# A change to a kernel

A Trainium2 kernel in raw Bass. Each change is traced through the code before it is run; then its result is given, and at the end why.

## The inputs

From the reference program:

~~~python
kernel_name = 'mk_adj_resnorm_d4_adj_256_d4dc5c'
~~~

The reference program's inputs, by name, type and shape:

~~~text
x: float32 [4096, 256]
adj: float32 [4096, 4096]
L0_gnn_Wqkv: float32 [256, 768]
L0_gnn_bqkv: float32 [768]
L0_gnn_Wout: float32 [256, 256]
L0_gnn_bout: float32 [256]
L0_gnn_graph_bias: float32 [1, 1, 1]
L1_gnn_W: float32 [256, 256]
L1_gnn_a: float32 [512]
L2_gnn_W: float32 [256, 256]
L2_gnn_b: float32 [256]
L3_gnn_W: float32 [256, 256]
~~~

## The kernel

This version passes the check below. Parts that the changes do not touch are left out, as marked.

~~~python
from contextlib import ExitStack
import concourse.bass as bass
from concourse import mybir
F32 = mybir.dt.float32
F32R = mybir.dt.float32r
BF16 = mybir.dt.bfloat16
ALU = mybir.AluOpType
ACT = mybir.ActivationFunctionType
AX = mybir.AxisListType
P = 128
N = 4096
D = 256
H = 4
HD = D // H
NT = N // P
DH = D // P
BANK = 512
# ... lines 18 to 31 left out
def first_and_rest(eng, count, body):
    body(0)
    with eng.Fori(1, count) as i:
        body(i)
class Space:
    def __init__(self, nc, ctx, phase):
        self.nc, self.ctx, self.phase = nc, ctx, phase
    def sb(self, name, shape, dtype=F32):
        return self.ctx.enter_context(self.nc.sbuf_tensor(f"{self.phase}_{name}", shape, dtype))
    def ps(self, name, shape=(P, BANK)):
        return self.ctx.enter_context(self.nc.psum_tensor(f"{self.phase}_{name}", list(shape), F32))
    def sem(self, name):
        return self.nc.alloc_semaphore(f"{self.phase}_{name}")
# ... lines 45 to 51 left out
class LayerNorm:
# ... lines 53 to 84 left out
    def normalise(self, dve, y, turn):
        dve.wait_ge(self.rstd_done, turn + 1)
        for t in range(self.tiles):
            dve.tensor_scalar(y[:, t, :], y[:, t, :], self.mean_var[:, t, 0:1], self.rstd[:, t:t + 1],
                              ALU.subtract, ALU.mult).then_inc(self.norm_done, 1)
# ... lines 90 to 95 left out
def layer0_attention(nc, shared, x, adj, Wqkv, bqkv, Wout, bout, graph_bias, v_heads, value_stored, x1, x1_stored, adjT):
    CT = 2
    CN = CT * P
    CHUNKS = N // CN
    PIECE = 1024
    PIECES = N // PIECE
    BEATS = CT * PIECES
    GROUP = NT // BEATS
# ... lines 104 to 107 left out
    HALF_TILES = NT // 2
    PT_SLOTS = 4
# ... lines 110 to 116 left out
    RUNS = N // RUN
# ... lines 118 to 126 left out
    BLOCK = BLOCK_TILES * P
    LATE_BLOCKS = 8
    SET_BLOCKS = N // P
    ROW_BLOCKS = SET_BLOCKS - LATE_BLOCKS
    WHOLE_SETS = 2
    BLOCKS = WHOLE_SETS * LATE_BLOCKS + NT // BLOCK_TILES * ROW_BLOCKS
    BLOCK_PLACES = 4
# ... lines 134 to 142 left out
    CHUNK_BLOCKS = sum(BLOCKS_AT.values())
# ... lines 144 to 146 left out
    with ExitStack() as ctx:
        sp = Space(nc, ctx, "at")
        kT = sp.sb("kT", [P, H, N], F32R)
        masked = sp.sb("masked", [P, MASKS, HALF], BF16)
        probs = sp.sb("probs", [P, BLOCK_PLACES * BLOCK + PLACES * CT * PIECE])
        bias = sp.sb("bias", [P, CT, N])
# ... lines 153 to 158 left out
        values = sp.sb("values", [P, TWINS, NT // TWINS, HD])
        pT = sp.sb("pT", [P, PT_SLOTS, GROUP * CN])
# ... lines 161 to 172 left out
        first = probs[:, 0:BLOCK_PLACES * BLOCK + 3 * CT * PIECE]
# ... lines 174 to 176 left out
        def in_first(at, *dims):
# ... lines 178 to 181 left out
            return first[:, at:at + size].rearrange(f"p ({' '.join(names)}) -> p {' '.join(names)}",
# ... lines 183 to 188 left out
        bk = first[:, 7680:7682]
        v_out = pT[:, 0:2, :].rearrange("p k (t d) -> p k t d", t=RUN_TILES)
# ... lines 191 to 221 left out
        pT_ready = sp.sem("pT_ready")
# ... lines 223 to 241 left out
        def half_at(c, i, e):
            t, pp = piece_at(i)
            g = 2 * i + e if c == 0 else 2 * BEATS + 2 * (len(NARROW) * (c - 1) + NARROW.index(i)) + e
# ... lines 245 to 247 left out
        def x_loads(c, first):
            return 16 * (2 * c + 1) if c == 0 or not first else 16 * 2 * c
# ... lines 250 to 253 left out
        def blocks_in(c, side, r):
            before = sum(n for slot, n in BLOCKS_AT.items() if slot < (side, r))
            first = CHUNK_BLOCKS * c + before
            return [b for b in range(first, first + BLOCKS_AT.get((side, r), 0)) if b < BLOCKS]
# ... lines 258 to 273 left out
        def halves(e):
            return slice(e * HD, (e + 1) * HD), slice((1 - e) * HD, (2 - e) * HD)
# ... lines 276 to 279 left out
        def sync_program(sync, early):
# ... lines 281 to 297 left out
            def store_block(b):
# ... lines 299 to 301 left out
                for g in range(SQUARES):
                    at = g * BLOCK_TILES * SQUARE
                    sync.dma_start(to[:, rows * (N // SET) + n * P // SET, k:k + BLOCK_KEYS, at:at + BLOCK_TILES * SQUARE],
# ... lines 305 to 349 left out
            def body(c, last):
                for h, half, side, j0 in sides():
                    for r in range(SIDE):
# ... lines 353 to 355 left out
                        elif side:
                            store_turned(c, side - 1, SIDE - 1)
                        elif c:
                            store_turned(c - 1, SIDES - 1, SIDE - 1)
                        if last:
                            early(sync, at)
# ... lines 362 to 400 left out
        def tensor_program(pe, early):
# ... lines 402 to 439 left out
            def make_scores(c, h, i, place=score_bank, unread=0, turned_out=0):
# ... lines 441 to 446 left out
                if turned_out:
                    pe.wait_ge(pT_ready, turned_out)
                else:
                    wait(pe, score_read, BEATS * u + i - unread)
                for bank in range(PIECE // BANK):
                    at = slice(bank * BANK, (bank + 1) * BANK)
                    col = pp * PIECE + bank * BANK
                    for part in range(2):
                        last = pe.matmul(place[:, at], q[:, q_place(h), part, t * P:(t + 1) * P],
                                         kT[:, h, col:col + BANK], start=part == 0, stop=part == 1)
                last.then_inc(score_made, 1)
            def turn_probs(s, j, place, place_read, place_copied):
                wait(pe, score_read, min(place_read, BEATS * UNITS))
                wait(pe, pT_ready, place_copied)
# ... lines 461 to 468 left out
            def aggregate(c, h, q):
# ... lines 470 to 473 left out
                pe.wait_ge(pT_ready, BEATS * s + 2 * (q + 1))
                for a in range(2 * GROUP):
                    side, slot = a % 2, (2 * q + a // GROUP) % PT_SLOTS
                    last = pe.matmul(o_bank[side * HD:(side + 1) * HD, 0:CN], values[:, q, a, :],
                                     pT[:, slot, a % GROUP * CN:(a % GROUP + 1) * CN], start=q == 0 and a < 2,
# ... lines 479 to 541 left out
            early(pe)
            pe.wait_ge(acc_ready, UNITS - 1)
            project(UNITS - 1, H - 1)
        def scalar_program(act):
            def keep_run(u):
                act.wait_ge(run_turned, u + 1)
                wait(act, value_made, 2 * (u - 1))
                act.activation(run_xT[:, u % 2, :], turn_bank[0][:], ACT.Copy).then_inc(run_kept, 1)
            def keep_keys(u, pair):
                act.wait_ge(key_made, 2 * u + pair + 1)
                for e in range(2):
                    rows = slice(e * HD, (e + 1) * HD)
# ... lines 554 to 556 left out
            def keep_xT(c):
                act.wait_ge(x_turned, c + 1)
                wait(act, q_made, H // 2 * c)
                act.activation(xT[:].rearrange("p a n -> p (a n)"), mixed_bank[:], ACT.Copy).then_inc(xT_ready, 1)
# ... lines 561 to 578 left out
            def keep_pT(s, j, place, first):
                act.wait_ge(turned, BEATS * s + j + 1)
                wait(act, aggregated, TWINS * s + j // 2 - 1)
                if first and j < 2:
                    for k in range(2):
                        act.wait_ge(value_stored[k], 16 * H * RUNS // 2)
                act.activation(pT[:, j % PT_SLOTS, :], place[:], ACT.Copy).then_inc(pT_ready, 1)
            def keep_oT(s):
                act.wait_ge(aggregated, TWINS * (s + 1))
                wait(act, projected, s)
                act.activation(oT[:], o_bank[:, 0:CN], ACT.Copy).then_inc(oT_ready, 1)
# ... lines 590 to 635 left out
        def vector_program(dve, early):
            def split_keys(u, pair):
                dve.wait_ge(key_hi, H * u + 2 * (pair + 1))
                for e in range(2):
                    rows, others = slice(e * HD, (e + 1) * HD), slice((1 - e) * HD, (2 - e) * HD)
                    at = slice(u * RUN, (u + 1) * RUN)
                    dve.scalar_tensor_tensor(out=kT[others, 2 * pair + e, at],
                                             in0=turn_bank[1][rows, pair * BANK:(pair + 1) * BANK],
                                             scalar=bk[rows, pair:pair + 1], in1=kT[rows, 2 * pair + e, at].bitcast(F32),
                                             op0=ALU.add, op1=ALU.subtract).then_inc(key_lo, 1)
# ... lines 646 to 681 left out
            def finish_q(c, h, e):
# ... lines 683 to 686 left out
                dve.scalar_tensor_tensor(out=q[rows, place, 1, :], in0=mixed_bank[rows, 0:CN], scalar=bias_row,
                                         in1=q[rows, place, 0, :].bitcast(F32), op0=ALU.add, op1=ALU.subtract)
                dve.tensor_scalar(q[others, place, 0, :], mixed_bank[rows, 0:CN], bias_row, None, ALU.add)\
                   .then_inc(q_lo, 1)
            def read_scores(c, h, i, place=score_bank):
# ... lines 692 to 699 left out
                elif h == 0:
                    dve.wait_ge(mask_used, half_at(c, i, 1)[0] + 1)
                at = slice(pp * PIECE, (pp + 1) * PIECE)
# ... lines 703 to 761 left out
            def body(c, last):
                for h, half, side, j0 in sides():
# ... lines 764 to 767 left out
                    for r in range(SIDE):
# ... lines 769 to 794 left out
                        if last:
                            early(dve, SIDE * side + r)
# ... lines 797 to 803 left out
def graph_layers(nc, shared, x1, adj, W1, a1, W2, b2, W3, x2, x3, out, adjT, x2_stored, x3_stored, out_stored):
    CT = 4
    CN = CT * P
    CHUNKS = N // CN
    PAIRS = NT // 2
    QUARTERS = 4
    QC = N // QUARTERS
    QP = PAIRS // QUARTERS
    ITEMS = QUARTERS * CT
    ALL = ITEMS * CHUNKS
    LEAD = ITEMS + CT
# ... lines 815 to 817 left out
    SQUARE = 32
    SQUARES = P // SQUARE
    PT_RING = 2
    KEPT = 4
    SETS = NT // KEPT
    RUNS = 2 * CHUNKS
    Y_LOAD = 5
    XS_RING = 4
    BLOCK_KEYS = P // SQUARE
    LATE_BLOCKS = 8
# ... lines 828 to 833 stand in the diff
    stored = [x2_stored, x3_stored, out_stored]
    def in_order(layer, c, k, t_first):
        if layer == 0:
            return t_first[:, c * CT + k, :]
        rows = (x2, x3)[layer - 1].rearrange("(s k q j) d -> s k j q d", k=KEPT, q=SQUARES, j=SQUARE)
        return rows[c, k]
    def parts_of(layer):
        return KEPT if layer < 2 else 1
    with ExitStack() as ctx:
# ... lines 843 to 858 stand in the diff
                size *= dim
            names = "abcd"[:len(dims)]
            sizes = {name: dim for name, dim in zip(names, dims)}
            return tensor[:, at:at + size].rearrange(f"p ({' '.join(names)}) -> p {' '.join(names)}", **sizes)
        weight = view(weights, 0, 2, QUARTERS, CT, QC)
# ... lines 864 to 869 stand in the diff
        turned_squares = early[:, 4096:4096 + 2 * CN].rearrange("p (b k t i) -> p b k t i", b=2, k=BLOCK_KEYS, t=CT)
        v_xT = view(weights, HALF_BIG + 3 * CT * QC, XT_RING, DH * CN)
        w_rows = view(dst_row, 3 * D, DH, D)
        a_rows = view(dst_row, (3 + DH) * D, 2, D)
        junk = dst_row[:, 7 * D:8 * D]
        wa_wide = view(dst_row, N - DH * P, DH, P)
        wa_dst = dst_row[:, N - DH * P - DH:N - DH * P]
        wa_src = dst_row[:, N - DH * P - 2 * DH:N - DH * P - DH]
        first_rows = view(dst_row, N - DH * P - 2 * DH - DVE_ROWS, DVE_ROWS // CT, CT)
# ... lines 879 to 885 stand in the diff
        row_sum = sp.sb("row_sum", [P, NT])
        no_row = sp.sb("no_row", [P, NT])
        row_safe = sp.sb("row_safe", [P, NT])
        half_power = sp.sb("half_power", [P, NT])
        inv_deg = [sp.sb(f"inv_deg{i}", [P, NT]) for i in (2, 3)]
        row_scale = [sp.sb(f"row_scale{i}", [P, NT]) for i in (2, 3)]
        max_part = sp.sb("max_part", [P, CT, QUARTERS + 1])
        max_dst = sp.sb("max_dst", [P, CT])
        max_sum = sp.sb("max_sum", [P, CT])
        max_leaky = sp.sb("max_leaky", [P, CT])
        shift = sp.sb("shift", [P, CT])
        sum_part = sp.sb("sum_part", [P, CT, QUARTERS])
# ... lines 898 to 901 left out
        pair_bank = [quad[:, 2 * i:2 * i + 2, :].rearrange("p a b -> p (a b)") for i in range(2)]
        four = sp.ps("four", (P, CT, BANK))
        upper = [four[:, i, :] for i in range(CT)]
        out_bank1 = [[upper[0], upper[1]], [upper[2], upper[3]]]
# ... lines 906 to 909 left out
        weights_loaded, w_in_loaded, late_loaded = sp.sem("weights_loaded"), sp.sem("w_in_loaded"), sp.sem("late_loaded")
# ... lines 911 to 915 left out
        wh_made, wh_kept, wh_read = sp.sem("wh_made"), sp.sem("wh_kept"), sp.sem("wh_read")
        dst_made, dst_ready = sp.sem("dst_made"), sp.sem("dst_ready")
        adj_loaded = [sp.sem(f"adj_loaded{i}") for i in range(2 * QUARTERS)]
        row_added, row_added_dve, row_steps = sp.sem("row_added"), sp.sem("row_added_dve"), sp.sem("row_steps")
        degree_steps = sp.sem("degree_steps")
        masked_dve, masked_pool = sp.sem("masked_dve"), sp.sem("masked_pool")
        edges_dve, edges_pool = sp.sem("edges_dve"), sp.sem("edges_pool")
        max_read, max_steps, shift_ready = sp.sem("max_read"), sp.sem("max_steps"), sp.sem("shift_ready")
        logit_ready, weight_ready = sp.sem("logit_ready"), sp.sem("weight_ready")
        sum_ready, inv_ready = sp.sem("sum_ready"), sp.sem("inv_ready")
        turned1, pT_ready, multiplied1 = sp.sem("turned1"), sp.sem("pT_ready"), sp.sem("multiplied1")
        out_back = sp.sem("out_back")
        tiles_loaded = [sp.sem(f"tiles_loaded{n}") for n in range(SETS)]
# ... lines 929 to 934 stand in the diff
        rows_hi_ready, rows_lo_ready = sp.sem("rows_hi_ready"), sp.sem("rows_lo_ready")
# ... lines 936 to 941 stand in the diff
            return e // ITEMS, e % ITEMS // CT, e % CT
        def by_pool(e):
            return e % 2 == 1 and e > DVE_ROWS and e != ITEMS - 1
        def corner_of(e):
            c, n, t = item(e)
            return c * CN % QC + t * P if n == c * CN // QC else None
        def masks_of(pool, e):
            return sum(by_pool(k) == pool for k in range(e + 1))
        def corners_of(pool, e):
# ... lines 951 to 989 left out
        def rows_at(r, pair):
            table = {0: LATE_TILES_2, CHUNKS - 1: TILES_IN_2, CHUNKS: LATE_TILES_3}.get(r, {})
            return [NT * (r > 0) + m for m in table.get(pair, ())]
        def load_x(sync, first, last, loaded):
            sync.wait_ge(shared.x1_stored, 16 * (last // 2))
            sync.dma_start(x_tile(first, last - first), old_tiles[0][:, first:last, :]).then_inc(v_loaded[loaded], 16)
        def load_first_adj(sync, n):
            sync.dma_start(weight[:, 0, n, :, :], adj_tiles[:, 0:CT, n * QC:(n + 1) * QC]).then_inc(adj_loaded[n], 16)
        def load_second_adj(sync, n):
            sync.dma_start(weight[:, 1, n, :, :], adj_tiles[:, CT:2 * CT, n * QC:(n + 1) * QC])\
                .then_inc(adj_loaded[QUARTERS + n], 16)
        def early_sync(sync, at):
# ... lines 1002 to 1013 left out
            if at == 25:
                sync.wait_ge(shared.turned, shared.turned_but_one)
                load_x(sync, 16, 30, 1)
                load_first_adj(sync, 3)
                for stored, blocks in zip(shared.block_stored, shared.blocks_stored):
                    sync.wait_ge(stored, blocks)
                load_second_adj(sync, 0)
            if at == 28:
                sync.wait_ge(shared.aggregated, shared.quarters - 2)
# ... lines 1023 to 1031 stand in the diff
                b = LATE_BLOCKS * (c + 1 - WHOLE_SETS) + k
                n = N // P - LATE_BLOCKS + k
                sync.wait_ge(late_turned, b + 1)
                to = adjT.rearrange("j (s k r) -> j s k r", k=CN // SQUARE, r=CN)
                at = n * BLOCK_KEYS % (CN // SQUARE)
                for g in range(SQUARES):
                    rows = slice(g * CT * SQUARE, (g + 1) * CT * SQUARE)
                    sync.dma_start(to[:, (c + 1) * (N // CN) + n * P // CN, at:at + BLOCK_KEYS, rows],
                                   turned_squares[g * SQUARE:(g + 1) * SQUARE, b % 2, :, :, :].rearrange("j k t i -> j k (t i)"))\
                        .then_inc(late_stored[b % 2], 16)
# ... lines 1042 to 1047 stand in the diff
                for q in range(SQUARES):
                    sync.dma_start(tiles[q * SQUARE:(q + 1) * SQUARE, n, :], kept[q, :, SETS * (r % CHUNKS) + n, :])\
                        .then_inc(tiles_loaded[n], 16)
            def load_y(layer, c):
                if layer == 0 and c == 0:
                    sync.wait_ge(turned1, 1)
                elif c == 0:
                    sync.wait_ge(stored[layer - 1], 16 * KEPT * CHUNKS)
                else:
                    sync.wait_ge(stored[layer], 16 * parts_of(layer) * c)
                for k in range(KEPT):
                    to = y[:, k, :] if layer == 0 else y[k * SQUARE:(k + 1) * SQUARE, :, :]
                    sync.dma_start(to, in_order(layer, c, k, old_tiles[layer])).then_inc(y_loaded, 16)
            def load_row_tile(layer, m):
                k = NT * (layer - 1) + m
                wait(sync, rows_lo_ready, k - XS_RING + 1)
                sync.wait_ge(stored[layer - 1], 16 * KEPT * (m // CT + 1))
                sync.dma_start(xs[:, k % XS_RING, :], old_tiles[layer][:, m, :]).then_inc(xs_loaded[k % XS_RING], 16)
            sync.wait_ge(shared.aggregated, shared.quarters)
            sync.dma_start(w_in, w2_rows).then_inc(w_in_loaded, 16)
            sync.wait_ge(shared.turned, shared.beats)
            load_adj(1, 2)
# ... lines 1070 to 1076 stand in the diff
                    if n == QUARTERS - 1:
                        load_y(0, c)
                    if c + 2 < CHUNKS:
                        load_adj(c + 2, n)
                    if n == 0 and c + 1 >= WHOLE_SETS:
                        for k in range(LATE_BLOCKS):
                            store_late(c, k)
            for stored_late in late_stored:
                sync.wait_ge(stored_late, 16 * SQUARES * LATE_BLOCKS * (CHUNKS - WHOLE_SETS) // 2)
            for m in range(13):
                load_row_tile(1, m)
            load_set(0, 0)
            load_set(0, 1)
            for m in range(13, 24):
                load_row_tile(1, m)
            load_set(0, 2)
            load_set(0, 3)
            for m in range(24, 28):
                load_row_tile(1, m)
# ... lines 1096 to 1101 stand in the diff
                    if c == 0 and n == Y_LOAD - 1:
                        for m in range(28, 32):
                            load_row_tile(layer, m)
                    if r == CHUNKS - 1:
                        for m in range(4 * n, 4 * n + 4) if n < 6 else range(24, 28) if n == SETS - 1 else ():
                            load_row_tile(2, m)
                    if n == (SETS - 1 if r == CHUNKS - 1 else Y_LOAD):
                        load_y(layer, c)
                    if r + 1 < RUNS:
                        load_set(r + 1, n)
            for t in range(CT):
                sync.wait_ge(ln.norm_done, CT * (3 * CHUNKS - 1) + t + 1)
                sync.dma_start(new_tiles[2][:, NT - CT + t, :], y[:, t, :]).then_inc(last_stored, 16)
            sync.wait_ge(last_stored, 16 * CT)
            sync.wait_ge(out_stored, 16 * (CHUNKS - 1))
        def gpsimd_program(pool):
# ... lines 1118 to 1132 left out
            def degrees():
                pool.wait_ge(row_steps, 3)
                pool.wait_ge(degree_steps, 1)
                pool.tensor_tensor(inv_deg[0][:], row_safe[:], half_power[:], ALU.pow).then_inc(degree_steps, 1)
                pool.tensor_tensor(inv_deg[1][:], row_sum[:], half_power[:], ALU.pow).then_inc(degree_steps, 1)
                pool.wait_ge(degree_steps, 3)
                pool.tensor_tensor(inv_deg[0][:], inv_deg[0][:], no_row[:], ALU.subtract).then_inc(degree_steps, 1)
                pool.wait_ge(degree_steps, 4)
                for scale, inv in zip(row_scale, inv_deg):
                    for q in range(SQUARES):
                        for k in range(KEPT):
                            pool.tensor_copy(scale[q * SQUARE:(q + 1) * SQUARE, :].rearrange("p (s k) -> p s k", k=KEPT)[:, :, k],
                                             inv[k * SQUARE:(k + 1) * SQUARE, :].rearrange("p (s q) -> p s q", q=SQUARES)[:, :, q])\
                                .then_inc(degree_steps, 1)
            for e in range(DVE_ROWS, LEAD):
                masks(e)
            for c in range(CHUNKS):
                for pair in range(PAIRS):
                    if c and pair == 6:
                        ln.power(pool, c - 1)
# ... lines 1153 to 1160 stand in the diff
                    store(C)
        def turn_x(pe, u):
            pe.wait_ge(v_loaded[u // 4], 16)
            if u == CHUNKS - 1:
                pe.wait_ge(v_loaded[2], 16)
            wait(pe, v_ready, u)
            for half in range(DH):
                for t in range(CT):
                    last = pe.transpose(upper[half][:, t * P:(t + 1) * P],
# ... lines 1170 to 1173 left out
        def tensor_program(pe):
# ... lines 1175 to 1218 left out
            def turn_pair(c, pair):
                g = PAIRS * c + pair
                if pair % QP == 0:
                    pe.wait_ge(weight_ready, ITEMS * c + CT * (pair // QP + 1))
                if g < 2:
                    pe.wait_ge(wh_read, CHUNKS)
                wait(pe, pT_ready, g - 1)
                for part in range(2):
                    col = (pair % QP * 2 + part) * P
                    for t in range(CT):
                        last = pe.transpose(pair_bank[g % 2][:, part * CN + t * P:part * CN + (t + 1) * P],
                                            weight[:, c % 2, pair // QP, t, col:col + P], ident[:])
                last.then_inc(turned1, 1)
            def multiply_pair(c, pair):
                g = PAIRS * c + pair
                pe.wait_ge(pT_ready, g + 1)
                if pair == 0:
                    if c == 0:
                        pe.wait_ge(v_ready, CHUNKS)
                    if c == 1:
# ... lines 1239 to 1244 stand in the diff
                        last = pe.matmul(out_bank1[c % 2][half], wh[:, m * D + half * P:m * D + (half + 1) * P],
                                         pT[:, g % PT_RING, part * CN:(part + 1) * CN], start=m == 0, stop=m == NT - 1)
                last.then_inc(multiplied1, 1)
            def back(c):
                for half in range(DH):
                    pe.wait_ge(outT_ready[half], c + 1)
                for t in range(CT):
                    for half in range(DH):
                        at = t % 2 * D + half * P
                        last = pe.transpose(out_bank1[c % 2][t // 2][:, at:at + P], outT[:, half, t * P:(t + 1) * P],
                                            ident[:])
                last.then_inc(out_back, 1)
            def project(r):
                C = CHUNKS + r
                for half in range(DH):
                    pe.wait_ge(outT_ready[half], C + 1)
                if r == CHUNKS:
                    pe.wait_ge(late_loaded, 16 * LATE_LOADS)
                pe.wait_ge(y_ready, C)
                w = w2 if r < CHUNKS else w3
# ... lines 1265 to 1273 left out
            def multiply_split(r, pair):
                g = PAIRS * r + pair
# ... lines 1276 to 1278 left out
                if c == 0:
                    pe.wait_ge(rows_lo_ready, NT * (layer - 1) + 2 * pair + 2)
                if pair == 0:
                    if r < 2:
                        pe.wait_ge(pT_ready, PAIRS * CHUNKS - 1 + r)
# ... lines 1284 to 1286 left out
                for part in range(2):
# ... lines 1288 to 1290 left out
                    first, final = m == 0, m == NT - 1
                    for half in range(DH):
                        at = slice(m * D + half * P, m * D + (half + 1) * P)
                        pe.matmul(out_bank3[r % 2][half], rows_hi[:, at], block_hi, start=first, stop=False)
# ... lines 1295 to 1297 left out
            for c in range(CHUNKS):
                for pair in range(PAIRS):
# ... lines 1300 to 1302 left out
                    elif c:
                        multiply_pair(c - 1, PAIRS - 1)
                    if pair == 2 and c:
                        back(c - 1)
            multiply_pair(CHUNKS - 1, PAIRS - 1)
            for r in range(RUNS):
                for pair in range(PAIRS):
# ... lines 1310 to 1316 left out
        def keep_out(eng, copy, half, C):
            if C < CHUNKS:
                eng.wait_ge(multiplied1, PAIRS * (C + 1))
                wait(eng, out_back, C)
                bank = out_bank1[C % 2][half]
            else:
                r = C - CHUNKS
                eng.wait_ge(multiplied3, PAIRS * (r + 1))
                eng.wait_ge(projected if r else out_back, r if r else CHUNKS)
                bank = out_bank3[r % 2][half]
            if C < CHUNKS:
                copy(outT[:, half, :], bank).then_inc(outT_ready[half], 1)
            else:
                copy(outT[:, half, :].rearrange("p (t g i) -> p g t i", t=CT, g=SQUARES),
                     bank.rearrange("p (g t i) -> p g t i", t=CT, g=SQUARES)).then_inc(outT_ready[half], 1)
        def scalar_program(act):
            def copy(out_, in_):
                return act.activation(out_, in_, ACT.Copy)
            def add_rows(e):
# ... lines 1336 to 1338 left out
                if t == 0:
                    act.wait_ge(adj_loaded[c % 2 * QUARTERS + n], 16 * (c // 2 + 1))
                if c >= WHOLE_SETS and n == QUARTERS - 1 and t == 0:
                    act.wait_ge(late_turned, LATE_BLOCKS * (c + 1 - WHOLE_SETS))
                part = weight[:, c % 2, n, t, :]
                act.activation(part, part, ACT.Copy, accum_out=row_part[:, c * CT + t, n:n + 1]).then_inc(row_added, 1)
            def exponential(e):
                c, n, t = item(e)
                if n == 0 and t == 0:
                    act.wait_ge(shift_ready, c + 1)
                    wait(act, inv_ready, c)
                act.wait_ge(logit_ready, e + 1)
                part = weight[:, c % 2, n, t, :]
                act.activation(part, part, ACT.Exp, bias=shift[:, t:t + 1], scale=1.0 - SLOPE,
                               accum_out=sum_part[:, t, n:n + 1]).then_inc(weight_ready, 1)
            def keep_pT(c, pair):
# ... lines 1355 to 1361 stand in the diff
                    act.wait_ge(degree_steps, 4 + 2 * SQUARES * KEPT)
# ... lines 1363 to 1368 stand in the diff
                               scale=row_scale[layer - 1][:, m:m + 1]).then_inc(rows_hi_ready, 1)
            def read_hi3(r, pair):
                g, n = PAIRS * r + pair, pair // 2
                slot = g % RING
                act.wait_ge(tiles_loaded[n], 16 * SQUARES * (r + 1))
                if g < 2:
                    act.wait_ge(logit_ready, ALL)
                elif g < RING:
                    act.wait_ge(multiplied1, PAIRS * (CHUNKS - 1) + QP * (g - 1))
                wait(act, multiplied3, g - RING + 1)
                part = pair % 2 * 2 * CN
                act.activation(split3[:, slot, 0, :], tiles[:, n, part:part + 2 * CN], ACT.Copy).then_inc(hi3_ready, 1)
            def keep_xT(u):
                act.wait_ge(v_turned, u + 1)
                wait(act, wh_made, CT * (u - XT_RING + 1))
                act.activation(v_xT[:, u % XT_RING, :], four[:, 0:DH, :].rearrange("p a b -> p (a b)"), ACT.Copy)\
                   .then_inc(v_ready, 1)
            def keep_wh(u, part):
                m = CT * u + 2 * part
                act.wait_ge(wh_made, m + 2)
                act.activation(x_tile(m, 2), quad[:, 2 * part:2 * part + 2, 0:D], ACT.Copy).then_inc(wh_kept, 1)
            for u in range(3):
                keep_xT(u)
            for u in range(CHUNKS):
                if u + 3 < CHUNKS:
                    keep_xT(u + 3)
                for part in range(2):
                    if u >= CHUNKS - 2:
                        exponential(2 * (u - CHUNKS + 2) + part)
                    keep_wh(u, part)
                for e in EARLY_ROWS.get(u, ()):
                    add_rows(e)
# ... lines 1401 to 1414 stand in the diff
                    if c == CHUNKS - 1 and pair in EARLY_SPLITS:
                        read_hi3(0, EARLY_SPLITS.index(pair))
            for r in range(RUNS):
                for pair in range(PAIRS):
                    if r or pair >= len(EARLY_SPLITS):
                        read_hi3(r, pair)
                    if pair == 1:
                        keep_out(act, copy, 0, CHUNKS + r - 1)
                    for k in rows_at(r, pair):
# ... lines 1424 to 1449 left out
        def vector_program(dve):
# ... lines 1451 to 1453 left out
            def read_max(e):
# ... lines 1455 to 1463 left out
                dve.tensor_tensor_reduce(out=part, in0=dst_row[:, n * QC:(n + 1) * QC], in1=part, scale=0.25,
                                         scalar=2 * NO_EDGE, op0=ALU.add, op1=ALU.max,
                                         accum_out=max_part[:, t, n:n + 1]).then_inc(max_read, 1)
                if c and e % ITEMS == ITEMS - 1:
                    make_shift(c)
            def read_half_max(e, half):
# ... lines 1470 to 1475 left out
                at = n * QC + half * CN
                dve.tensor_tensor_reduce(out=part, in0=dst_row[:, at:at + CN], in1=part, scale=0.25,
                                         scalar=2 * NO_EDGE, op0=ALU.add, op1=ALU.max,
                                         accum_out=max_part[:, t, n + half:n + half + 1]).then_inc(max_read, 1)
            def maxima_of(e):
                return e + 1 + (CT if e >= ITEMS - CT else 0)
            def make_shift(c):
                dve.wait_ge(max_read, maxima_of(ITEMS * (c + 1) - 1))
                at = slice(c * CT, (c + 1) * CT)
                dve.tensor_reduce(max_dst[:], max_part[:, :, 0:QUARTERS + (c == 0)], AX.X, ALU.max).then_inc(max_steps, 1)
# ... lines 1486 to 1488 left out
                dve.scalar_tensor_tensor(out=max_sum[:], in0=max_dst[:], scalar=4.0, in1=minus_src[:, at],
                                         op0=ALU.mult, op1=ALU.subtract).then_inc(max_steps, 1)
# ... lines 1491 to 1494 left out
                wait(dve, weight_ready, ITEMS * c)
                dve.scalar_tensor_tensor(out=shift[:], in0=minus_src[:, at], scalar=-1.0, in1=max_leaky[:],
                                         op0=ALU.mult, op1=ALU.subtract).then_inc(shift_ready, 1)
            def logits(e):
# ... lines 1499 to 1502 left out
                part = weight[:, c % 2, n, t, :]
                dve.scalar_tensor_tensor(out=part, in0=dst_row[:, n * QC:(n + 1) * QC],
                                         scalar=minus_src[:, c * CT + t:c * CT + t + 1],
                                         in1=part, op0=ALU.max, op1=ALU.add).then_inc(logit_ready, 1)
            def turn_late(c, k):
                b = LATE_BLOCKS * (c + 1 - WHOLE_SETS) + k
                n = QUARTERS - 1
                dve.wait_ge(adj_loaded[(c + 1) % 2 * QUARTERS + n], 16 * ((c + 1) // 2 + 1))
                wait(dve, late_stored[b % 2], 16 * SQUARES * (b // 2))
# ... lines 1512 to 1517 stand in the diff
                dve.tensor_reduce(sum_all[:], sum_part[:], AX.X, ALU.add).then_inc(sum_ready, 1)
                dve.wait_ge(sum_ready, c + 1)
                dve.reciprocal(inv_sum[:], sum_all[:]).then_inc(inv_ready, 1)
            def add_out(c):
                dve.wait_ge(out_back, c + 1)
                dve.wait_ge(y_loaded, 16 * KEPT * (c + 1))
                dve.wait_ge(inv_ready, c + 1)
                for t in range(CT):
                    last = dve.scalar_tensor_tensor(out=y[:, t, :], in0=out_bank1[c % 2][t // 2][:, t % 2 * D:(t % 2 + 1) * D],
# ... lines 1527 to 1531 left out
            def sum_rows():
                dve.wait_ge(row_added_dve, DVE_ROWS + 1)
                dve.wait_ge(row_added, ALL - DVE_ROWS)
                dve.tensor_reduce(row_sum[:], row_part[:], AX.X, ALU.add).then_inc(row_steps, 1)
                dve.wait_ge(row_steps, 1)
                dve.tensor_scalar(no_row[:], row_sum[:], 0.0, None, ALU.is_equal).then_inc(row_steps, 1)
                dve.wait_ge(row_steps, 2)
                dve.tensor_tensor(row_safe[:], row_sum[:], no_row[:], ALU.add).then_inc(row_steps, 1)
            def split_lo(k):
                layer, m = k // NT + 1, k % NT
                dve.wait_ge(rows_hi_ready, k + 1)
                dve.scalar_tensor_tensor(out=rows_lo[:, m * D:(m + 1) * D], in0=xs[:, k % XS_RING, :],
                                         scalar=row_scale[layer - 1][:, m:m + 1],
                                         in1=rows_hi[:, m * D:(m + 1) * D].bitcast(F32),
                                         op0=ALU.mult, op1=ALU.subtract).then_inc(rows_lo_ready, 1)
            def read_lo3(r, pair):
                g, n = PAIRS * r + pair, pair // 2
                slot, part = g % RING, pair % 2 * 2 * CN
                dve.wait_ge(hi3_ready, g + 1)
                dve.tensor_tensor(split3[:, slot, 1, :], tiles[:, n, part:part + 2 * CN],
                                  split3[:, slot, 0, :].bitcast(F32), ALU.subtract).then_inc(lo3_ready, 1)
            def add_relu(layer, c, ts):
                C = CHUNKS * layer + c
                if C == CHUNKS:
                    dve.wait_ge(late_loaded, 16 * LATE_LOADS)
# ... lines 1557 to 1566 left out
            def add_old(layer, c):
                C = CHUNKS * layer + c
# ... lines 1569 to 1576 left out
            def finish_last(C):
                dve.wait_ge(y_loaded, 16 * KEPT * (C + 1))
                dve.wait_ge(y_ready, C)
                for t in range(CT):
                    dve.wait_ge(last_projected, t + 1)
                    dve.tensor_scalar(relu[:, t, :], last_banks[t][:, 0:D],
                                      inv_deg[1][:, NT - CT + t:NT - CT + t + 1], 0.0, ALU.mult, ALU.max)\
# ... lines 1584 to 1600 left out
            def keep_dst(u):
                dve.wait_ge(dst_made, u + 1)
                dve.tensor_copy(dst_row[:, u * CN:(u + 1) * CN], upper[2 + u % 2]).then_inc(dst_ready, 1)
            def keep_src(u):
                dve.wait_ge(wh_kept, 2 * (u + 1))
# ... lines 1606 to 1637 left out
            for c in range(CHUNKS):
                for pair in range(PAIRS):
                    e = ITEMS * c + LEAD + pair
                    if pair == 1 and c:
                        keep_out(dve, dve.tensor_copy, 1, c - 1)
                    masks(e - 1)
                    read_max(e - 2)
                    logits(e - 3)
                    if WHOLE_SETS <= c + 1 < CHUNKS:
                        for k in LATE_AT.get(pair, ()):
                            turn_late(c, k)
                    if pair == 4 and c:
                        add_out(c - 1)
                    if pair == 7 and c:
# ... lines 1652 to 1664 stand in the diff
                for pair in range(PAIRS):
                    if r or pair >= len(EARLY_SPLITS):
                        read_lo3(r, pair)
                    if pair == 1:
                        keep_out(dve, dve.tensor_copy, 1, CHUNKS + r - 1)
                    if r == 0 and pair == 4:
                        add_out(CHUNKS - 1)
                    if r == CHUNKS and pair == 4:
                        add_rows(layer, c)
# ... lines 1674 to 1688 left out
def build(nc, x, adj, Wqkv, bqkv, Wout, bout, graph_bias, W1, a1, W2, b2, W3, out):
    v_heads = nc.dram_tensor("v_heads", [H, P, NT, HD], F32, kind="Internal").ap()
    x1 = nc.dram_tensor("x1", [N, D], F32, kind="Internal").ap()
    x2 = nc.dram_tensor("x2", [N, D], F32, kind="Internal").ap()
    x3 = nc.dram_tensor("x3", [N, D], F32, kind="Internal").ap()
    adjT = nc.dram_tensor("adjT", [32, N * N // 32], F32, kind="Internal").ap()
    value_stored = [nc.alloc_semaphore(f"value_stored{k}") for k in range(2)]
    x1_stored, x2_stored = nc.alloc_semaphore("x1_stored"), nc.alloc_semaphore("x2_stored")
    x3_stored, out_stored = nc.alloc_semaphore("x3_stored"), nc.alloc_semaphore("out_stored")
    with ExitStack() as ctx:
        shared = Shared(Space(nc, ctx, "all"), x1_stored)
        first = layer0_attention(nc, shared, x, adj, Wqkv, bqkv, Wout, bout, graph_bias, v_heads, value_stored, x1, x1_stored, adjT)
        others, early = graph_layers(nc, shared, x1, adj, W1, a1, W2, b2, W3, x2, x3, out, adjT, x2_stored, x3_stored,
# ... lines 1702 to 1704 left out
        def _(sync):
            first[0](sync, early[0])
            others[0](sync)
        @block.gpsimd
        def _(pool):
            first[1](pool)
            others[1](pool)
        @block.tensor
        def _(pe):
            first[2](pe, early[1])
            others[2](pe)
        @block.scalar
        def _(act):
            first[3](act)
            others[3](act)
        @block.vector
        def _(dve):
            first[4](dve, early[2])
# ... lines 1723 to 1725 left out
def kernel(**inputs):
# ... lines 1727 to 1735 left out
    out = nc.dram_tensor("out", [N, D], F32, kind="ExternalOutput").ap()
# ... lines 1737 to 1739 left out
~~~

## The check

Each version is built for the chip and then run in the instruction-level simulator with its race detector on. The run must end, and the outputs must be finite and agree with the reference within bounds. A version can fail by a data race, a semaphore race, a deadlock, NaN or inf, wrong values, a read of memory that it has not written, or a refusal by the build. The simulator fills memory that was never written with NaN and refuses most reads of bytes that still belong to an earlier tile.

## Change 1, to the kernel above

~~~diff
--- before.py
+++ after.py
@@ -828,6 +828,7 @@
     WHOLE_SETS = 2
     LATE_AT = {3: (0, 1), 5: (2, 3), 6: (4, 5), 7: (6, 7)}
     HALF_BIG = QUARTERS * CT * QC
+    SPLIT_PAIRS = (10, 12, 14)
     adj_tiles, w1_rows, w2_rows, w3_rows = tiles_of(adj), tiles_of(W1), tiles_of(W2), tiles_of(W3)
     old_tiles = [tiles_of(x1), tiles_of(x2), tiles_of(x3)]
     new_tiles = [tiles_of(x2), tiles_of(x3), tiles_of(out)]
@@ -843,16 +844,26 @@
         sp = Space(nc, ctx, "gl")
         first_use = ExitStack()
         with first_use:
-            first = Space(nc, first_use, "gl_first")
-            weights = first.sb("weights", [P, 2 * HALF_BIG])
-            dst_row = first.sb("dst_row", [P, N])
-            wh = first.sb("wh", [P, NT * D])
+            with ExitStack() as plain:
+                first = Space(nc, plain, "gl_first")
+                weights = first.sb("weights", [P, 2 * HALF_BIG])
+                dst_row = first.sb("dst_row", [P, N])
+                wh = first.sb("wh", [P, NT * D])
+            rounded = Space(nc, first_use, "gl_rounded")
+            weights_r = rounded.sb("weights", [P, 2 * HALF_BIG], F32R)
+            rounded.sb("dst_row", [P, N])
+            wh_r = rounded.sb("wh", [P, NT * D], F32R)
         rows_hi = sp.sb("rows_hi", [P, NT * D], F32R)
         rows_lo = sp.sb("rows_lo", [P, NT * D], F32R)
         units = sp.sb("units", [P, HALF_BIG])
         split3 = sp.sb("split3", [P, RING, 2, 2 * CN], F32R)
         row_part = sp.sb("row_part", [P, NT, QUARTERS])
-        early = sp.sb("early", [P, 5892])
+        with ExitStack() as plain:
+            early = Space(nc, plain, "gl").sb("early", [P, 5122])
+        early_r = sp.sb("early_r", [P, 5122], F32R)
+        with ExitStack() as plain:
+            late = Space(nc, plain, "gl").sb("late", [P, 6 * D])
+        late_r = sp.sb("late_r", [P, 6 * D], F32R)
         def view(tensor, at, *dims):
             size = 1
             for dim in dims:
@@ -864,6 +875,8 @@
         pT = view(early, 0, PT_RING, 2 * CN)
         relu = view(early, 0, CT, D)
         tiles = view(units, 0, SETS, KEPT * CN)
+        pT_hi = view(early_r, 0, PT_RING, 2 * CN)
+        weight_r = view(weights_r, 0, 2, QUARTERS, CT, QC)
         outT = view(early, 2048, DH, CN)
         y = view(early, 3072, CT, D)
         xs = view(early, 4096, XS_RING, D)
@@ -879,7 +892,7 @@
         w_ext = view(early, 0, DH, D + 1)
         w_in = view(early, 4610, DH, D)
         w2 = sp.sb("w2", [P, DH, D])
-        w3 = sp.sb("w3", [P, DH, D])
+        w3 = view(late, 2 * DH * D, DH, D)
         b_rows = sp.sb("b_rows", [P, D])
         ident = shared.ident
         minus_src = sp.sb("minus_src", [P, NT])
@@ -929,6 +942,7 @@
         hi3_ready, lo3_ready = sp.sem("hi3_ready"), sp.sem("lo3_ready")
         multiplied3, projected = sp.sem("multiplied3"), sp.sem("projected")
         late_turned, late_stored = sp.sem("late_turned"), [sp.sem(f"late_stored{k}") for k in range(2)]
+        wh_hi_ready, wh_lo_ready, pT_lo_ready = sp.sem("wh_hi_ready"), sp.sem("wh_lo_ready"), sp.sem("pT_lo_ready")
         outT_ready = [sp.sem(f"outT_ready{i}") for i in range(DH)]
         xs_loaded = [sp.sem(f"xs_loaded{i}") for i in range(XS_RING)]
         last_projected, last_added, last_stored = sp.sem("last_projected"), sp.sem("last_added"), sp.sem("last_stored")
@@ -936,6 +950,12 @@
         y_loaded, relu_ready, y_ready = sp.sem("y_loaded"), sp.sem("relu_ready"), sp.sem("y_ready")
         WEIGHT_LOADS = 3
         LATE_LOADS = 2
+        def split_wh(i):
+            at = slice(2 * SPLIT_PAIRS[i] * D, 2 * (SPLIT_PAIRS[i] + 1) * D)
+            return late_r[:, 2 * i * D:2 * (i + 1) * D], wh_r[:, at], wh[:, at]
+        def pT_lo(c, pair, half, count):
+            col = pair % QP * 2 * P
+            return weight_r[:, c % 2, pair // QP, half * CT // 2:half * CT // 2 + count, col:col + 2 * P]
         def x_tile(m, count=1):
             return wh[:, m * D:(m + count) * D].rearrange("p (a b) -> p a b", a=count)
         def item(e):
@@ -1023,9 +1043,14 @@
                 sync.dma_start(w_ext[:, :, 0:D], w1_rows).then_inc(w_ext_loaded, 16)
                 load_second_adj(sync, 1)
         def sync_program(sync):
+            def wait_split(c, n):
+                for pair in SPLIT_PAIRS:
+                    if pair // QP == n:
+                        sync.wait_ge(multiplied1, PAIRS * c + pair + 1)
             def load_adj(c, n):
                 if c > 1:
                     sync.wait_ge(turned1, PAIRS * (c - 2) + QP * (n + 1))
+                    wait_split(c - 2, n)
                 sync.dma_start(weight[:, c % 2, n, :, :], adj_tiles[:, c * CT:(c + 1) * CT, n * QC:(n + 1) * QC])\
                     .then_inc(adj_loaded[c % 2 * QUARTERS + n], 16)
             def store_late(c, k):
@@ -1042,6 +1067,7 @@
             def load_set(r, n):
                 if r == 0:
                     sync.wait_ge(turned1, PAIRS * (CHUNKS - 1) + QP * (n // 2 + 1))
+                    wait_split(CHUNKS - 1, n // 2)
                 else:
                     sync.wait_ge(lo3_ready, PAIRS * (r - 1) + 2 * (n + 1))
                 kept = adjT.rearrange("j (g q x) -> q j g x", q=SQUARES, x=KEPT * CN)
@@ -1070,7 +1096,6 @@
             load_x(sync, 30, 32, 2)
             sync.wait_ge(wh_made, NT)
             load_adj(1, 3)
-            sync.dma_start(w3[:], w3_rows).then_inc(late_loaded, 16)
             sync.dma_start(b_rows[:], b2.rearrange("(o d) -> o d", o=1).to_broadcast([P, D])).then_inc(late_loaded, 16)
             for c in range(CHUNKS - 1):
                 for n in range(QUARTERS):
@@ -1096,6 +1121,8 @@
             load_y(0, CHUNKS - 1)
             for n in range(4, SETS):
                 load_set(0, n)
+            sync.wait_ge(multiplied1, PAIRS * CHUNKS)
+            sync.dma_start(w3[:], w3_rows).then_inc(late_loaded, 16)
             for r in range(RUNS):
                 layer, c = layer_and_chunk(r)
                 for n in range(SETS):
@@ -1153,8 +1180,8 @@
                     if c and pair == 8:
                         store(c - 1)
                     masks(ITEMS * c + LEAD + pair)
-                if c == CHUNKS - 2:
-                    degrees()
+                    if c == CHUNKS - 2 and pair == 12:
+                        degrees()
             for C in range(CHUNKS - 1, 3 * CHUNKS):
                 ln.power(pool, C)
                 if C < 3 * CHUNKS - 1:
@@ -1239,6 +1266,24 @@
                         pe.wait_ge(dst_ready, CHUNKS)
                         pe.wait_ge(w_ready, 1)
                     wait(pe, y_ready, c - 1)
+                if pair in SPLIT_PAIRS:
+                    i = SPLIT_PAIRS.index(pair)
+                    if c == 0:
+                        pe.wait_ge(wh_lo_ready, i + 1)
+                    pe.wait_ge(pT_lo_ready, len(SPLIT_PAIRS) * c + i + 1)
+                    wh_hi, wh_lo, _ = split_wh(i)
+                    for part in range(2):
+                        m = 2 * pair + part
+                        hi = pT_hi[:, g % PT_RING, part * CN:(part + 1) * CN]
+                        lo = pT_lo(c, pair, part, CT // 2)
+                        for half in range(DH):
+                            at = slice(part * D + half * P, part * D + (half + 1) * P)
+                            bank = out_bank1[c % 2][half]
+                            pe.matmul(bank, wh_hi[:, at], hi, start=m == 0, stop=False)
+                            pe.matmul(bank.rearrange("p (a b) -> p a b", a=CT // 2), wh_hi[:, at], lo, start=False, stop=False)
+                            last = pe.matmul(bank, wh_lo[:, at], hi, start=False, stop=m == NT - 1)
+                    last.then_inc(multiplied1, 1)
+                    return
                 for part in range(2):
                     m = 2 * pair + part
                     for half in range(DH):
@@ -1355,7 +1400,14 @@
                 g = PAIRS * c + pair
                 act.wait_ge(turned1, g + 1)
                 wait(act, multiplied1, g - PT_RING + 1)
-                act.activation(pT[:, g % PT_RING, :], pair_bank[g % 2], ACT.Copy).then_inc(pT_ready, 1)
+                if pair in SPLIT_PAIRS:
+                    act.activation(pT_hi[:, g % PT_RING, :], pair_bank[g % 2], ACT.Copy).then_inc(pT_ready, 1)
+                else:
+                    act.activation(pT[:, g % PT_RING, :], pair_bank[g % 2], ACT.Copy).then_inc(pT_ready, 1)
+            def split_wh_hi(i):
+                act.wait_ge(wh_kept, SPLIT_PAIRS[i] + 1)
+                wh_hi, _, of = split_wh(i)
+                act.activation(wh_hi, of, ACT.Copy).then_inc(wh_hi_ready, 1)
             def split_hi(k):
                 layer, m = k // NT + 1, k % NT
                 if k == 0:
@@ -1363,6 +1415,7 @@
                 act.wait_ge(xs_loaded[k % XS_RING], 16 * (k // XS_RING + 1))
                 if layer == 1:
                     act.wait_ge(turned1, PAIRS * (CHUNKS - 1))
+                    act.wait_ge(multiplied1, PAIRS * (CHUNKS - 2) + SPLIT_PAIRS[-1] + 1)
                 else:
                     act.wait_ge(multiplied3, PAIRS * (CHUNKS - 1) + m // 2 + 1)
                 act.activation(rows_hi[:, m * D:(m + 1) * D], xs[:, k % XS_RING, :], ACT.Copy,
@@ -1401,14 +1454,16 @@
             for c in range(CHUNKS):
                 for pair in range(PAIRS):
                     keep_pT(c, pair)
+                    if c == 0 and 2 <= pair < 2 + len(SPLIT_PAIRS):
+                        split_wh_hi(pair - 2)
                     if pair == 1 and c:
                         keep_out(act, copy, 0, c - 1)
                     add_rows(ITEMS * c + LEAD + pair)
                     if pair < PAIRS - QP:
                         exponential(ITEMS * c + CT + pair)
-                    elif pair >= PAIRS - 2 and c + 1 < CHUNKS:
-                        for t in range(2):
-                            exponential(ITEMS * (c + 1) + 2 * (pair - PAIRS + 2) + t)
+                    elif pair == PAIRS - 2 and c + 1 < CHUNKS:
+                        for t in range(CT):
+                            exponential(ITEMS * (c + 1) + t)
                     if c == CHUNKS - 1:
                         for m in TILES_IN_1.get(pair, ()):
                             split_hi(m)
@@ -1512,6 +1567,16 @@
                 block = weight[:, (c + 1) % 2, n, :, k * P:(k + 1) * P]
                 dve.transpose(turned_squares[:, b % 2, :, :, :], block.rearrange("p t (k i) -> p k t i", i=SQUARE))\
                    .then_inc(late_turned, 1)
+            def split_wh_lo(i):
+                dve.wait_ge(wh_hi_ready, i + 1)
+                wh_hi, wh_lo, of = split_wh(i)
+                dve.tensor_tensor(wh_lo, of, wh_hi.bitcast(F32), ALU.subtract).then_inc(wh_lo_ready, 1)
+            def keep_pT_lo(c, pair):
+                g = PAIRS * c + pair
+                dve.wait_ge(pT_ready, g + 1)
+                dve.tensor_tensor(pT_lo(c, pair, 0, CT), pair_bank[g % 2].rearrange("p (a b) -> p a b", a=CT),
+                                  pT_hi[:, g % PT_RING, :].bitcast(F32).rearrange("p (a b) -> p a b", a=CT), ALU.subtract)\
+                   .then_inc(pT_lo_ready, 1)
             def invert_sums(c):
                 dve.wait_ge(weight_ready, ITEMS * (c + 1))
                 wait(dve, y_ready, c)
@@ -1652,13 +1717,17 @@
                         ln.normalise(dve, y, c - 1)
                     if pair == 12:
                         invert_sums(c)
+                    if c == 0 and 5 <= pair < 5 + len(SPLIT_PAIRS):
+                        split_wh_lo(pair - 5)
+                    if pair in SPLIT_PAIRS:
+                        keep_pT_lo(c, pair)
+                        if c == CHUNKS - 2:
+                            sum_rows()
                     if c == CHUNKS - 1:
                         for m in TILES_IN_1.get(pair, ()):
                             split_lo(m)
                         if pair in EARLY_SPLITS:
                             read_lo3(0, EARLY_SPLITS.index(pair))
-                if c == CHUNKS - 2:
-                    sum_rows()
             for r in range(RUNS):
                 layer, c = layer_and_chunk(r - 1)
                 quick = r in (0, CHUNKS)
~~~

### Trace

1. The diff, hunk by hunk:
   - `SPLIT_PAIRS = (10, 12, 14)` is added.
   - `weights`, `dst_row` and `wh` get a second allocation (`weights_r` and `wh_r` in F32R) after the first is released. `early` shrinks from 5892 to 5122 columns and gains the twin `early_r`. `late`/`late_r` (1536 columns) are new.
   - `pT_hi` and `weight_r` are views. `w3` moves into `late` at column 1024.
   - Three semaphores are added: `wh_hi_ready`, `wh_lo_ready`, `pT_lo_ready`. The helpers `split_wh` and `pT_lo` are added.
   - Sync: `wait_split` goes into `load_adj` and `load_set`, and the `w3` load moves behind `multiplied1` 128.
   - Pool: `degrees()` moves to c = 6, pair 12.
   - PE: split pairs use three matmuls per half and part.
   - ACT: `keep_pT` writes `pT_hi` for split pairs, `split_wh_hi` is added, `split_hi` gains a wait, and the four lead exponentials all go to pair 14.
   - DVE: `split_wh_lo` and `keep_pT_lo` are added, and `sum_rows()` moves inside `if pair in SPLIT_PAIRS`.

2. Space. The change adds 6144 B for `late`, removes 3080 B from `early` and 2048 B for `w3`: net +1016 B. The early views still fit: `xs` ends at 4096 + 1024 = 5120, `turned_squares` at 5120, `w_in` at 4610 + 512 = 5122. Known sizes: weights, dst_row and wh are 180224 B, row_part 512, early 20488, late 6144, w2 2048, b_rows 1024, which gives 210440 of about 212992. About 1.1 KiB of [P, NT] tensors and 0.2 KiB of printed small ones follow, plus small ones in left-out lines and the identity, whose size is left out. The exact total cannot be formed; the printed part fits.

3. Layout of `pT_lo`. For pair 10, `pair // QP` = 2 and `col` = 2·2·128 = 512. DVE writes [P, 4, 256] from the bank viewed as a=4, so a = 0,1 is part 0 and a = 2,3 is part 1. PE reads slices `half * CT // 2` with count 2: 0..1 for part 0, 2..3 for part 1. The output view [P, 2, 256] is one 512-column bank. No split pair holds m = 0 or m = 31, so start and stop stay with pairs 0 and 15. This closes.

4. Can `turn_pair(c, 12)` overwrite `pair_bank[0]` while DVE reads it for pair 10? PE waits only for the ACT copy there, but `multiply_pair(c, 10)` stands between, and it waits `pT_lo_ready, 3c + 1`. Closed. The DVE write into the transposed weight follows `pT_ready, g + 1`, which ACT raised after `turned1, g + 1`. Closed.

5. Reuse of the low parts. `load_adj(c, 2)` now waits `multiplied1` 16(c−2) + 11, and `load_adj(c, 3)` waits 13 and 15. `load_set(0, 4..7)` waits the same for chunk 7. `split_hi` writes over half 0, whose last user is chunk 6, and waits 96 + 15. All three close.

6. `wh`. ACT copies pairs 10, 12, 14 after `wh_kept` 11, 13, 15. DVE subtracts in place after `wh_hi_ready`, and PE waits `wh_lo_ready, i + 1` in chunk 0. `w3` occupies the columns of i = 2, and its load waits `multiplied1, 128`. `late_loaded` still gets two increments, matching `LATE_LOADS`. Closed.

7. The ACT exponentials at c = 6, pair 14 need `shift_ready` 8. `make_shift(7)` runs when `read_max(127)` runs: 114 + pair = 127, so DVE pair 13. DVE up to pair 13 needs ACT only up to keep_pT(6,12) and exponential(111), which ACT does by pair 12. No cycle there.

8. How often does `sum_rows` run? CHUNKS = 4096 / 512 = 8. The printed lines are `if pair in SPLIT_PAIRS:` / `keep_pT_lo(c, pair)` / `if c == CHUNKS - 2:` / `sum_rows()`. At c = 6 it runs at pair 10, at pair 12 and at pair 14: three times, where the earlier code ran it once after the pair loop.

9. First run, pair 10. It waits `row_added, ALL - DVE_ROWS`. ACT issues `add_rows(96 + 20 + pair)`, so item 127 comes at ACT pair 11. ACT pair 11 needs `turn_pair(6, 11)` and `multiplied1` for pair 9, both free of DVE work behind `sum_rows`; `keep_pT_lo(6, 10)` precedes it. The late turns that item 124 needs are done by DVE pair 7. So DVE only pauses and resumes. `row_steps` goes 1, 2, 3 and each internal wait orders its read. No hang.

10. Second run, pair 12. All waits on counts are already met. `dve.tensor_reduce(row_sum[:], ...)` raises `row_steps` to 4, and `dve.wait_ge(row_steps, 1)` passes at once because the value is at least 3. `tensor_scalar(no_row[:], row_sum[:], ...)` then reads `row_sum` with no effective wait on its producer. The Trainium skill (the VectorE page) says that the pipeline drain does not make a same-engine read-after-write safe. The same holds for `no_row` under `wait_ge(row_steps, 2)`, and again at pair 14.

11. The cross-engine side. Pool runs `degrees()` at c = 6, pair 12, after `pool.wait_ge(row_steps, 3)`, which the first run alone meets. Pool then reads `row_safe[:]` and `row_sum[:]` in the two `pow` instructions and `no_row[:]` in the subtract. DVE at pairs 12 and 14 rewrites `row_sum`, `no_row` and `row_safe`. Does a DVE wait cover the Pool reads? `sum_rows` waits only on `row_added_dve`, `row_added` and `row_steps`; none comes from `degrees()`. Its own increments go to `degree_steps`, which the printed DVE lines before pair 12 do not await. `y_ready` waits there concern earlier chunks' residual adds in `add_out`, and Pool's `ln.power(c - 1)` at pair 6 and the stores at pair 8 come before `degrees()`, so they order nothing after it. By pair 14 no DVE line forces `degrees()` to have finished either. Read and write stay unordered.

12. Would the values show it first? The repeated runs recompute identical numbers from a complete `row_part`, so values would mostly stay right. `row_steps` is raised only by DVE in queue order, so its threshold 3 has a single first meeting; the defect is one of memory ordering.

13. Weighing. Steps 3 to 7 and step 9 close without a fault. Step 2 leaves a small doubt about space. Steps 10 and 11 are met on every schedule: `row_sum`, `no_row` and `row_safe` are rewritten at pairs 12 and 14 of chunk 6, with stale internal waits and against unguarded Pool reads. The first is the `row_sum` read in the second `sum_rows`, or the Pool read beside it. The forecast is that the race detector reports a data race on one of these SBUF tensors.

Verdict before the run: it fails with a data race (chance of passing: 5 in 100).

### Result

The version failed with a data race.

~~~text
RaceCondition: Single-core race (core 0)
WRITE(gl_row_sum) without proper synchronization with prior op READ(gl_row_sum) which is Pool instruction #357, but this WRITE is only synchronized with Pool instructions through #353.
Prior Instruction I-3698 :  PL TensorTensor out=[dt.float32@gl_inv_deg3_set:[[32, 128], [1, 32]]] in=[dt.float32@gl_row_sum_set:[[32, 128], [1, 32]], dt.float32@gl_half_power_set:[[32, 128], [1, 32]]] op=AluOpType.pow  update:S[gl_degree_steps]++1
Current Instruction I-30812 : DVE TensorReduce wait:S[gl_row_added]>=116 out=[dt.float32@gl_row_sum_set:[[32, 128], [1, 32]]] in=[dt.float32@gl_row_part_set:[[128, 128], [4, 32], [1, 4]]] op=AluOpType.add axis=AxisListType.X  update:S[gl_row_steps]++1
~~~

## Trying a fix

Step 11 found this fault: the repeated `dve.tensor_reduce(row_sum[:], ...)`, whose wait is `gl_row_added` >= 116, overwrites `gl_row_sum` while Pool #357, the second `pow`, is unordered with it. The write is synchronised only through Pool #353. A repair must make `sum_rows()` run once.

~~~diff
--- before.py
+++ after.py
@@ -1722,5 +1722,5 @@
                     if pair in SPLIT_PAIRS:
                         keep_pT_lo(c, pair)
-                        if c == CHUNKS - 2:
+                        if c == CHUNKS - 2 and pair == SPLIT_PAIRS[0]:
                             sum_rows()
                     if c == CHUNKS - 1:
~~~

Only the call at chunk 6, pair 10 remains, so `row_steps` ends at 3, its internal waits order their reads, and nothing rewrites the tensors that Pool reads after its wait for 3. Pair 10 waits for ACT's row item 127 at ACT pair 11, which needs no later DVE work. The build accepted the space. The remaining risk is a second fault in chunk 7, in the later `w3` load or in left-out lines. Chance of passing: 88 in 100.

The patched version passed the check.

The pass confirms that one call, at pair 10 of chunk 6, ends the race; it was not run on a chip. The patch cures the fault and gives up no part of the change. "A repair must make `sum_rows()` run once" is too strong: repeated runs with their own `row_steps` thresholds and a wait for Pool's reads would also be ordered. The forecast's "needs no later DVE work" rests partly on left-out lines of `add_rows` and of the PE pair loop, which set the order of `turn_pair` and `multiply_pair`.

## Why change 1 failed

The deciding rule is in the message: a write must be ordered after the earlier read on another engine. Before the change, `sum_rows()` stood after the pair loop of chunk 6 and ran once, so `row_steps` 3 meant the last write of all three tensors that Pool reads.

On a chip the values would likely survive: each repeat recomputes the same numbers from a `row_part` already complete, so a stale or overlapping read finds the same bytes. Not run.

The trace in hindsight. Step 8 decided it by counting three calls at pairs 10, 12 and 14, and step 11 named the exact pair of accesses.

Step 13 is half borne out. Its "The first is the `row_sum` read in the second `sum_rows`" is not what was reported: the message names the `row_sum` write of `tensor_reduce` against the Pool read. Its other alternative, the Pool read, holds. Whether the write is the one at pair 12 or at pair 14 is not named.

Steps 4 and 9 rest on left-out lines for the order of `turn_pair` and `multiply_pair`, and step 11 partly on unprinted DVE waits; the message bears out step 11.

Step 10's waits that pass at once, with `row_steps` already 3, are absent from the patched version, which calls `sum_rows` once. Its pass also settles the space doubt of step 2.

To carry over. When a once-only call is moved into a loop under a membership test, count how many iterations satisfy the test. Then check whether a repeated write has a wait on the consumer that the first run's semaphore count already released.
